# Moving turned probabilities through DRAM: scratch row layout, copy-back DMA and its semaphore count

A Trainium2 kernel in raw Bass, reviewed for correctness before it was run.

## The reference

~~~python
import numpy as np
import jax
import jax.numpy as jnp
def _softmax(x, axis=-1):
    return jax.nn.softmax(x, axis=axis)
def _gelu(x):
    return jax.nn.gelu(x, approximate=True)
def _silu(x):
    return jax.nn.silu(x)
def _sigmoid(x):
    return jax.nn.sigmoid(x)
def _layernorm(x, axis=-1, eps=1e-05):
    m = jnp.mean(x, axis=axis, keepdims=True)
    v = jnp.var(x, axis=axis, keepdims=True)
    return (x - m) / jnp.sqrt(v + eps)
def _scatter_add(tgt, idx, src, axis=0):
    return tgt.at[idx].add(src)
def _segment_sum(src, seg, n):
    return jax.ops.segment_sum(src, seg, n)
kernel_name = 'mk_seq_postln_d1_jaxref_r8_41ce86'
def setup_inputs(seed: int=0):
    np.random.seed(seed)
    _w = jnp.asarray
    def _L0_attn_setup():
        import jax, jax.numpy as jnp
        import numpy as np
        HEADS = 16
        DIM_HEAD = 64
        B, T, C = (4, 256, 128)
        def apply_rope(x):
            d = x.shape[-1]
            seq_len = x.shape[1]
            inv_freq = 1.0 / 10000.0 ** (jnp.arange(0, d, 2, dtype=jnp.float32) / d)
            pos = jnp.arange(seq_len, dtype=jnp.float32)
            ang = pos[:, None] * inv_freq[None, :]
            sin = jnp.sin(ang)[None]
            cos = jnp.cos(ang)[None]
            x1, x2 = (x[..., 0::2], x[..., 1::2])
            rot = jnp.stack([x1 * cos - x2 * sin, x1 * sin + x2 * cos], axis=-1)
            return rot.reshape(x.shape)
        key = jax.random.key(seed)
        ks = jax.random.split(key, 6)
        inner = HEADS * DIM_HEAD
        w = 0.02
        return {'x': jax.random.normal(ks[0], (B, T, C), dtype=jnp.float32), 'Wq': jax.random.normal(ks[1], (C, inner), dtype=jnp.float32) * w, 'Wk': jax.random.normal(ks[2], (C, inner), dtype=jnp.float32) * w, 'Wv': jax.random.normal(ks[3], (C, inner), dtype=jnp.float32) * w, 'Wo': jax.random.normal(ks[4], (inner, C), dtype=jnp.float32) * w, 'bo': jnp.zeros((C,), dtype=jnp.float32)}
    _L0_attn_in = _L0_attn_setup()
    def _L0_ffn_setup():
        import jax, jax.numpy as jnp
        import numpy as np
        B, S, H, E, K, I = (4, 256, 128, 8, 2, 512)
        GATE_EPS = 1e-06
        LN_EPS = 1e-05
        key = jax.random.key(seed)
        k0, k1, k2, k3 = jax.random.split(key, 4)
        x = jax.random.normal(k0, (B, S, H), jnp.float32)
        gate_w = jax.random.normal(k1, (E, H), jnp.float32) * np.float32(np.sqrt(2.0 / (H + E)))
        expert_bias = jnp.zeros((E,), jnp.float32)
        w_up = jax.random.normal(k2, (E, I, H), jnp.float32) * np.float32(np.sqrt(2.0 / (H + I)))
        w_down = jax.random.normal(k3, (E, H, I), jnp.float32) * np.float32(np.sqrt(2.0 / (H + I)))
        return {'x': x, 'gate_w': gate_w, 'expert_bias': expert_bias, 'w_up': w_up, 'w_down': w_down}
    _L0_ffn_in = _L0_ffn_setup()
    _d = {'L0_attn_x': _L0_attn_in['x'], 'L0_attn_Wq': _L0_attn_in['Wq'], 'L0_attn_Wk': _L0_attn_in['Wk'], 'L0_attn_Wv': _L0_attn_in['Wv'], 'L0_attn_Wo': _L0_attn_in['Wo'], 'L0_attn_bo': _L0_attn_in['bo'], 'L0_ffn_gate_w': _L0_ffn_in['gate_w'], 'L0_ffn_expert_bias': _L0_ffn_in['expert_bias'], 'L0_ffn_w_up': _L0_ffn_in['w_up'], 'L0_ffn_w_down': _L0_ffn_in['w_down']}
    _x0 = _d['L0_attn_x']
    _d['L0_attn_x'] = jax.random.normal(jax.random.fold_in(jax.random.key(seed), 1), (8, 512, 128), dtype=_x0.dtype)
    del _x0
    return _d
def reference(L0_attn_x, L0_attn_Wq, L0_attn_Wk, L0_attn_Wv, L0_attn_Wo, L0_attn_bo, L0_ffn_gate_w, L0_ffn_expert_bias, L0_ffn_w_up, L0_ffn_w_down):
    def _L0_attn_ref(x, Wq, Wk, Wv, Wo, bo):
        import jax, jax.numpy as jnp
        import numpy as np
        HEADS = 16
        DIM_HEAD = 64
        B, T, C = (4, 256, 128)
        def apply_rope(x):
            d = x.shape[-1]
            seq_len = x.shape[1]
            inv_freq = 1.0 / 10000.0 ** (jnp.arange(0, d, 2, dtype=jnp.float32) / d)
            pos = jnp.arange(seq_len, dtype=jnp.float32)
            ang = pos[:, None] * inv_freq[None, :]
            sin = jnp.sin(ang)[None]
            cos = jnp.cos(ang)[None]
            x1, x2 = (x[..., 0::2], x[..., 1::2])
            rot = jnp.stack([x1 * cos - x2 * sin, x1 * sin + x2 * cos], axis=-1)
            return rot.reshape(x.shape)
        b, t, c = x.shape
        h, d = (HEADS, DIM_HEAD)
        scale = d ** (-0.5)
        def split_heads(z):
            return z.reshape(b, t, h, d).transpose(0, 2, 1, 3).reshape(b * h, t, d)
        q = split_heads(x @ Wq)
        k = split_heads(x @ Wk)
        v = split_heads(x @ Wv)
        q = apply_rope(q)
        k = apply_rope(k)
        sim = jnp.einsum('bid,bjd->bij', q, k) * scale
        causal = jnp.tril(jnp.ones((t, t), dtype=bool))
        sim = jnp.where(causal[None], sim, -jnp.inf)
        attn = jax.nn.softmax(sim, axis=-1)
        out = jnp.einsum('bij,bjd->bid', attn, v)
        out = out.reshape(b, h, t, d).transpose(0, 2, 1, 3).reshape(b, t, h * d)
        return out @ Wo + bo
    def _L0_ffn_ref(x, gate_w, expert_bias, w_up, w_down):
        import jax, jax.numpy as jnp
        import numpy as np
        B, S, H, E, K, I = (4, 256, 128, 8, 2, 512)
        GATE_EPS = 1e-06
        LN_EPS = 1e-05
        logits = jnp.einsum('bsh,eh->bse', x, gate_w) + expert_bias
        weights = jax.nn.softmax(logits, axis=-1)
        top_w, top_i = jax.lax.top_k(weights, K)
        top_w = top_w / (jnp.sum(top_w, axis=-1, keepdims=True) + GATE_EPS)
        sparse_w = jnp.sum(jax.nn.one_hot(top_i, E, dtype=weights.dtype) * top_w[..., None], axis=-2)
        out = jnp.zeros_like(x)
        for e in range(E):
            h = jax.nn.gelu(jnp.einsum('bsh,ih->bsi', x, w_up[e]), approximate=False)
            y = jnp.einsum('bsi,hi->bsh', h, w_down[e])
            out = out + sparse_w[..., e:e + 1] * y
        mu = jnp.mean(out, axis=-1, keepdims=True)
        var = jnp.mean(jnp.square(out - mu), axis=-1, keepdims=True)
        out = (out - mu) * jax.lax.rsqrt(var + LN_EPS)
        return out + x
    x = L0_attn_x
    x = _layernorm(x + _L0_attn_ref(x, L0_attn_Wq, L0_attn_Wk, L0_attn_Wv, L0_attn_Wo, L0_attn_bo), axis=-1)
    x = _layernorm(x + _L0_ffn_ref(x, L0_ffn_gate_w, L0_ffn_expert_bias, L0_ffn_w_up, L0_ffn_w_down), axis=-1)
    return x
_drawn_inputs = setup_inputs
def setup_inputs(seed=0):
    import zlib
    import numpy as np
    out = dict(_drawn_inputs(seed))
    spreads = {'L0_attn_bo': (0.0, 0.1), 'L0_ffn_expert_bias': (0.0, 0.1)}
    factors = {'L0_attn_Wq': 8.0, 'L0_attn_Wk': 8.0}
    for name, (base, spread) in spreads.items():
        noise = np.random.default_rng([zlib.crc32(name.encode()), seed]).standard_normal(out[name].shape)
        drawn = base * np.exp(spread * noise) if base else spread * noise
        out[name] = jnp.asarray(drawn.astype(out[name].dtype))
    for name, factor in factors.items():
        out[name] = (out[name] * factor).astype(out[name].dtype)
    return out
~~~

## The kernel before

This version passed the check below.

Parts that the change does not touch are left out, as marked.

~~~python
import concourse.bass as bass
from concourse import mybir
from contextlib import ExitStack
from itertools import accumulate
F32 = mybir.dt.float32
F32R = mybir.dt.float32r
ALU = mybir.AluOpType
ACT = mybir.ActivationFunctionType
AX = mybir.AxisListType
P = 128
B, T, C = 8, 512, 128
D = 64
HEADS = 16
PAIRS = HEADS // 2
E, I = 8, 512
QB = T // P
NT = B * QB
IB = I // P
UNITS = B * PAIRS
BLK = 2 * QB
ORDER = [(0, 3), (1, 3), (0, 2), (1, 2), (0, 0), (1, 0), (0, 1), (1, 1)]
GROUPS = [[3], [2, 0], [1]]
FIRST_OF = [0, 2, 6]
DONE_BY = [2, 6, 8]
PLAIN = 2
SWAPPED = 2 * 16
SQ = 32
LANES = P // SQ
LOADED = LANES * 16
VS = 4
VBLOCKS = B * PAIRS // VS * QB
K = 2
def tiles_begun(batches):
    return (batches * T * K + E * (P - 1)) // P
TILES = tiles_begun(B)
TABLE = TILES + -TILES % 4
REGION = B * T + P
SPARE = E * REGION
Y0 = 2 * E * P
SPARES = SPARE + (E - 1) * P
XT, GROUP = 20, 4
HEAD, FRONT = B // 4, B // 2
KNOWN = B - 2
EARLY = (FRONT * T * K - E * (P - 1)) // P
EARLY -= EARLY % GROUP
PARTS = ((0, QB // 2), (QB // 2, QB))
CLASSES = B - FRONT + 1 + len(PARTS)
AB_SEGMENTS, LATE_SEGMENTS = 2 * E, CLASSES * E
COMPLETE = [EARLY + E] * HEAD + [tiles_begun(max(FRONT, b + 1)) for b in range(HEAD, B - 1)]
PART_COMPLETE = [TILES - (QB - end) * K for first, end in PARTS]
DIRECT = 3
FIRST_DIRECT, LAST_ROWS = TILES - DIRECT, (PARTS[-1][1] - PARTS[-1][0]) * P
LAST_ROW = Y0 + (B * T - LAST_ROWS) * K
assert FIRST_DIRECT >= PART_COMPLETE[-2]
BIG = 2.0 ** 20
ROW = C + 2
LN_EPS = 1e-5
SEED, LOGITS_READ, SHIFTED, CHOSEN, RANKS_READ, SLOTS, ROUTE = 5, 6, 8, 19, 24, 32, 32
HIGH_AT, SPLIT_AT = 1, 4
STATS_AT, NORM_AT, TURN_AT, LOGITS_AT, PICK_AT, CHOOSE_AT, RANK_AT, PLACE_AT = 1, 2, 3, 4, 5, 6, 7, 0
HEAD_AT, FRONT_AT = (HEAD + 1) * PAIRS, (FRONT + 1) * PAIRS
SUMS_AT, REST_AT, NEXT_AT = FRONT_AT + 4, FRONT_AT + 5, FRONT_AT + PAIRS + 1
EARLY_AT, TABLE_AT = FRONT_AT + 6, FRONT_AT + PAIRS
BIAS_AT = 6
UP_AT = {58: (4,), 59: (5,), 60: (0, 1), 61: (2, 3), 62: (6, 7)}
POOL_SET = 11
MAGIC = 1.5 * 2.0 ** 23
STEPS_AT, STEPS_SET = 12, 4 + 2 * CLASSES + 1
COUNTED_HEAD, COUNTED_FRONT, COUNTED_EARLY, COUNTED_REST, COUNTED_NEXT = 8, 20, 31, 45, (52, 59)
I32 = mybir.dt.int32
BF16 = mybir.dt.bfloat16
LAST_TURN, LAST_LOGITS, LAST_EXP, LAST_RANK, LAST_TABLE, LAST_SENDS = 3, 4, 5, 7, 11, 7
LAST_COPY, LAST_PADS = 11, {21: (0, 1, 2, 3), 22: (4, 5), 23: (6, 7)}
LOAD_AT = {51: (0, 1), 58: (2, 3), 66: (4,)}
SUM_AT = {42: 0, 43: 1, 50: 2, 52: 3, 58: 4, 61: 5, 69: 6}
ADD_AT = {47: 0, 49: 1, 55: 2, 57: 3, 64: 4, 66: 5}
ROOTS_AT = {45: 0, 53: 1, 62: 2}
REFINE_AT = {46: 0, 54: 1, 63: 2}
FACTORS_AT = {54: (0, HEAD), 63: (HEAD, FRONT)}
MEET_AT, CLEAR_AT = 58, 20
NORM2_AT = {58 + i: (i // QB, i % QB, i % QB + 1) for i in range(HEAD * QB)}
NORM2_AT.update({67 + i: (HEAD, i, i + 1) for i in range(QB // 2)})
POOL_NORMS, LAST_NORMS = (0, 0, 0, 1, 1, 1, 0, 0), QB - PARTS[1][0]
AHEAD, XLEAD, W_LOADS = GROUP, 4, 18
EXPERTS_AT = {W_LOADS - AHEAD + 4 * i: (W_LOADS + 8 * i, min(W_LOADS + 8 * i + 8, TILES)) for i in range((TILES - W_LOADS + 7) // 8)}
EARLY_PLACES_AT = {50: (0, 8), 52: (8, 16), 54: (16, EARLY)}
EARLY_NUMBERS_AT = {51: (0, 8), 53: (8, 16), 55: (16, W_LOADS)}
PLACES_AT = {t: (t, min(t + 8, TILES)) for t in range(EARLY, TILES, 8)}
SPACE = 448
WARM = 9
GATE_EPS = 1e-6
ROOT_SEED = float(0x5F3759DF)
NEWTON, STEPS = 3, 4
NEG = -3.0e38
HUGE = 3.0e38
def build_block(nc, xT_h, x_h, wqk_h, wv_h, wo_h, bo_h, cos_h, sin_h, gate_h, ebias_h, wup_h, wdown_h, xrows, yrows, turns, out_h):
    ctx = ExitStack()
    with ctx:
        def sb(name, shape, dtype=F32):
            return ctx.enter_context(nc.sbuf_tensor(name, shape, dtype))
        def in_turn(first, then):
            with ExitStack() as attention_only:
                held = [attention_only.enter_context(nc.sbuf_tensor(*of)) for of in first]
            return held, sb(*then)
        def ps(name, shape=(P, 512)):
            return ctx.enter_context(nc.psum_tensor(name, list(shape), F32))
        def sem(name):
            return ctx.enter_context(nc.semaphore(name))
        ident = sb("ident", [P, P])
        causal = sb("causal", [P, T])
        cos_t = sb("cos_t", [P, T])
        sin_t = sb("sin_t", [P, T])
        bo_t = sb("bo_t", [P, C])
        gate_t = sb("gate_t", [P, E])
        ebias_t = sb("ebias_t", [P, E])
        order = sb("order", [P, E])
        before_t = sb("before_t", [P, P], BF16)
        ones_t = sb("ones_t", [P, P], BF16)
        row_id = sb("row_id", [P, NT, K], I32)
        tile_col, late_col, row_col = (sb(n, [P, 1]) for n in ("tile_col", "late_col", "row_col"))
        region_late = sb("region_late", [P, E])
        expert_step = sb("expert_step", [P, LATE_SEGMENTS + 1])
        eps_t, eps_sum, eps_half = (sb(n, [P, 1]) for n in ("eps_t", "eps_sum", "eps_half"))
        warm = sb("warm", [P, 1])
        region = sb("region", [P, E])
        pad_rows = sb("pad_rows", [P, ROW + 2 * E - 1])
        x_acc = sb("x_acc", [P, NT, C])
        x_next = sb("x_next", [P, T])
        x_hi, x_lo = ([sb(f"{n}{i}", [P, T], F32R) for i in range(2)] for n in ("x_hi", "x_lo"))
        wqk = sb("wqk", [P, PAIRS // 2, 2, 4 * P], F32R)
        wv_parts = sb("wv_parts", [P, 2, PAIRS * P], F32R)
        wo = [sb(f"wo{i}", [P, C]) for i in range(2)]
        qk = [sb(f"qk{i}", [P, 2, T]) for i in range(2)]
        qT, kT = ([qk[i][:, which, :] for i in range(2)] for which in range(2))
        shared = sb("shared", [P, 3 * QB * VS * P + PAIRS * P])
        V = [shared[:, i * QB * VS * P:(i + 1) * QB * VS * P].rearrange("p (b n) -> p b n", b=QB) for i in (1, 0)]
        wup = shared[:, QB * VS * P:QB * VS * P + E * I]
        wv = shared[:, 2 * QB * VS * P:2 * QB * VS * P + PAIRS * P]
        turning = shared[:, 2 * QB * VS * P + PAIRS * P:2 * QB * VS * P + PAIRS * P + 4 * T].rearrange("p (i t) -> p i t", t=T)
        q_cos, q_rot, k_rot, k_even = (turning[:, i, :] for i in range(4))
        qk_rot = turning[:, 1:3, :]
        PT = [sb(f"PT{i}", [P, T // SQ, 2 * QB, SQ]) for i in range(2)]
        OT = [sb(f"OT{i}", [P, T]) for i in range(2)]
        Sm_of = {3: sb("Sm3", [P, 2, T]), 2: sb("Sm2", [P, 2, 3 * P]), 0: sb("Sm0", [P, 2, P]), 1: sb("Sm1", [P, 2, 2 * P])}
        Sm = [Sm_of[qb][:, h, :] for h, qb in ORDER]
        (Pr_all, turned_pr, k_odd), f_acc = in_turn(
            [("Pr_all", [P, QB * (QB + 1) * P], F32), ("turned_pr", [P, LANES, 2 * QB, SQ], F32), ("k_odd", [P, T], F32)],
            ("f_acc", [P, NT, C], F32))
        k_cos = [k_even, k_odd[:, :]]
        ends = list(accumulate((qb + 1) * P for h, qb in ORDER))
        Pr = [Pr_all[:, end - (qb + 1) * P:end] for end, (h, qb) in zip(ends, ORDER)]
        nmax = sb("nmax", [P, BLK])
        rsum = [sb(f"rsum{i}", [P, BLK]) for i in range(2)]
        rinv = sb("rinv", [P, BLK])
        st = sb("st", [P, QB, 6])
        mv = sb("mv", [P, QB, 2])
        rstd, var_eps, root_t = (sb(n, [P, QB]) for n in ("rstd", "var_eps", "root_t"))
        half_bits = sb("half_bits", [P, QB], I32)
        x1T = sb("x1T", [P, T])
        x_first = x1T
        lg, wt, w2, slots_f = (sb(n, [P, QB, E]) for n in ("lg", "wt", "w2", "slots_f"))
        cc = sb("cc", [P, QB, E], BF16)
        chosen = sb("chosen", [P, K, QB, E])
        placed = sb("placed", [P, K, QB, E])
        m1, m2, s1, den = (sb(n, [P, QB]) for n in ("m1", "m2", "s1", "den"))
        best = sb("best", [P, K, QB])
        before_n = sb("before_n", [P, QB + 1, E])
        next_row = before_n[:, 0, :]
        slot_f = sb("slot_f", [P, K, QB])
        slot = [sb(f"slot{i}", [P, K, QB], I32) for i in range(2)]
        pay = [sb(f"pay{i}", [P, QB, K, ROW]) for i in range(2)]
        count, counted_t = sb("count", [P, len(PARTS), E]), sb("counted_t", [P, E])
        head, full, used, later, part = (sb(n, [P, E]) for n in ("head", "full", "used", "later", "part"))
        begun_all = sb("begun_all", [P, CLASSES, E])
        begun = [begun_all[:, i, :] for i in range(CLASSES)]
        left = sb("left", [P, E + 1])
        sums = [sb(f"sums{i}", [P, LATE_SEGMENTS + LATE_SEGMENTS + 1]) for i in range(2)]
        starts = sb("starts", [P, LATE_SEGMENTS + 1])
        starts_ab = sb("starts_ab", [P, AB_SEGMENTS + 1])
# ... lines 180 to 200 left out
        ROOTS = [[(0, 0, HEAD)], [(0, HEAD, FRONT), (1, 0, HEAD)], [(0, FRONT, KNOWN), (1, HEAD, FRONT)],
# ... lines 202 to 222 left out
        SB = [S_all[:, i, :] for i in range(4)]
        TB = ps("TB", (P, 2, 512))
        AO = ps("AO", (P, 2, 512))
        AB, OB = AO[:, 0, :], AO[:, 1, :]
# ... lines 227 to 241 left out
        def pt_block_rows(p, qb):
            return PT[p][:, LANES * qb:LANES * qb + LANES, 0:2 * qb + 2, :].rearrange("k a c s -> k c a s")
        def pt_rows(p, h, kb):
            return PT[p][:, LANES * kb:, 2 * kb + h, :]
        XB, HB, FB = [AB[:, 0:P], TB[:, 1, 0:P]], SB[0:3], [OB[:, 0:C], TB[:, 0, 0:C]]
        consts_in, rope_in, w0_in = sem("consts_in"), sem("rope_in"), sem("w0_in")
# ... lines 248 to 264 left out
        y_read = sem("y_read")
        turned, stored, turns_in = sem("turned"), sem("stored"), sem("turns_in")
        transposed = sem("transposed")
        pt_ready = sem("pt_ready")
        pv_done = sem("pv_done")
        o_ready = sem("o_ready")
        y_done = sem("y_done")
        x_set = sem("x_set")
        chain = sem("chain")
        direct_ready = sem("direct_ready")
        roots_known, inverted_known = sem("roots_known"), sem("inverted_known")
        cleared, token_found, met = sem("cleared"), sem("token_found"), sem("met")
        tokens_set = sem("tokens_set")
        routed = sem("routed")
        refined, x1_ready = sem("refined"), sem("x1_ready")
        pay_copied, x1_kept = sem("pay_copied"), sem("x1_kept")
        x1_tr, x1T_ready = sem("x1_tr"), sem("x1T_ready")
        logits_done = sem("logits_done")
        gate_exp = sem("gate_exp")
        ranked = sem("ranked")
        rows_sent = [sem(f"rows_sent{i}") for i in range(3)]
        pad_set, pads_ready, pads_sent = sem("pad_set"), sem("pads_ready"), sem("pads_sent")
        spare_sent = sem("spare_sent")
        tables_ready = sem("tables_ready")
        steps_set = sem("steps_set")
        places_ready, places_turned = sem("places_ready"), sem("places_turned")
        w_in = sem("w_in")
        xt_in = [sem(f"xt_in{i}") for i in range(XT)]
        x_tr, xT_ready = sem("x_tr"), sem("xT_ready")
        up_done, gelu_done = sem("up_done"), sem("gelu_done")
        w_tile_in = [sem(f"w_tile_in{i}") for i in range(AHEAD)]
        w_ready = sem("w_ready")
        down_done, y_ready = sem("down_done"), sem("y_ready")
        y_turn = sem("y_turn")
        ys_sent = [sem(f"ys_sent{i}") for i in range(XT)]
        y_in = [sem(f"y_in{i}") for i in range(B - 1)]
        y_last_in = [sem(f"y_last_in{i}") for i in range(QB)]
        summed, last_summed, spaced = sem("summed"), sem("last_summed"), sem("spaced")
        counted = sem("counted")
        gathered1, gathered2 = sem("gathered1"), sem("gathered2")
        var1, var2, root1, root2 = (sem(n) for n in ("var1", "var2", "root1", "root2"))
        inverted1, inverted2 = sem("inverted1"), sem("inverted2")
        added, factors_ready, normed2 = sem("added"), sem("factors_ready"), sem("normed2")
        last_normed, end_normed = sem("last_normed"), sem("end_normed")
        out_sent = sem("out_sent")
        def pad_row(i):
            return pad_rows[:, i:i + ROW]
        def x_tile(b, i):
            return x_acc[:, bass.ds(b * QB + i, 1), :].rearrange("p a c -> p (a c)")
        def y_buf(b):
            flat = PT[b // 4][:, :, :, :].rearrange("p t c s -> p (t c s)")
            n = QB * K * C
            return flat[:, (b % 4) * n:(b % 4 + 1) * n].rearrange("p (t c) -> p t c", t=QB)
        block = ctx.enter_context(nc.Block())
        def wait(eng, semaphore, count):
            if not isinstance(count, int) or count > 0:
                eng.wait_ge(semaphore, count)
        def last_batch(batch):
            return batch == B - 1
        def attention_units(emit):
            for u in range(UNITS):
                emit(u, u % 2, u % PAIRS, u // PAIRS, u == 0, u == UNITS - 1)
        def tiles(eng, emit, late=None):
            for t in range(TILES):
                if t == EARLY and late is not None:
                    late()
                emit(t, t % XT, t == 0, t == TILES - 1)
        def values(engine, table, at, n, limit):
            return nc.values_load_multi_w_load_instructions(table[0:1, bass.ds(at, n)], engines=[engine], min_val=0, max_val=limit)[1]
        def sent(b):
            return rows_sent[2] if b >= KNOWN else rows_sent[b % 2]
        def route_bank(b):
            return SB[3]
        def factors_of(b):
            return b // 2 + 1 if b < KNOWN else b - KNOWN + KNOWN // 2 + 1
        ZERO = LATE_SEGMENTS
        def lengths(i):
            return sums[0][:, ZERO + 1 + E * i:ZERO + 1 + E * i + E]
        def prefix(engine, done, n, dst):
            src = 0
            for k in (1, 2, 4, 8, 16, 32):
                if k < n:
                    out = dst[:, 0:n + 1] if 2 * k >= n else sums[1 - src][:, ZERO:ZERO + n + 1]
                    done(engine.tensor_tensor(out, sums[src][:, ZERO:ZERO + n + 1], sums[src][:, ZERO - k:ZERO + n + 1 - k], ALU.add))
                    src = 1 - src
        @block.sync
        def _(sp):
            def attention_loads(u, p, n, batch, first, last):
                if first:
                    sp.dma_start(x_first[:, :], xT_h[:, 0:T]).then_inc(x0_in, 16)
                    sp.dma_start(cos_t[:, :], cos_h).then_inc(rope_in, 16)
                    sp.dma_start(w_stage[0][:, 2 * P:4 * P], wqk_h[:, 2 * P:4 * P]).then_inc(wqk_in[0], 16)
                    sp.dma_start(sin_t[:, :], sin_h).then_inc(rope_in, 16)
                    sp.dma_start(wv, wv_h).then_inc(wv_in, 16)
                    for i in range(1, PAIRS // 2):
                        sp.dma_start(w_stage[i][:, :], wqk_h[:, i * 4 * P:(i + 1) * 4 * P]).then_inc(wqk_in[i], 16)
                    for dst, src in ((bo_t, bo_h), (gate_t, gate_h), (ebias_t, ebias_h)):
                        sp.dma_start(dst[:, :], src).then_inc(consts_in, 16)
                if n == 0 and not last_batch(batch):
                    wait(sp, x_high, batch)
                    wait(sp, x_split, batch)
                    if batch == 1:
                        sp.wait_ge(v_proj, 3 * QB)
                    sp.dma_start(x_next[:, :], xT_h[:, bass.ds(batch * T + T, T)]).then_inc(x_next_in, 16)
                wait(sp, y_done, u - 1)
                sp.dma_start(wo[p][:, :], wo_h[bass.ds((u % PAIRS) * P, P), :]).then_inc(wo_in[p], 16)
                if first:
                    load_x(0)
                if n == 2 and not last_batch(batch):
                    load_x(batch + 1)
                if 1 <= u < 1 + E:
                    e = u - 1
                    sp.dma_start(wdown[:, e * IB:e * IB + IB, :], wdown_h[:, e * IB:e * IB + IB, :]).then_inc(w_in, 16)
                    sp.wait_ge(pad_set, 2)
                    sp.dma_start(xrows[SPARE + e * P:SPARE + e * P + P, :], pad_row(E + e)).then_inc(spare_sent, 16)
                if n == TURN_AT and batch > 0:
                    copy_rows(batch - 1)
                if u == CLEAR_AT:
                    for i in range(LAST_ROWS * K // P):
                        sp.dma_start(yrows[LAST_ROW + i * P:LAST_ROW + i * P + P, :], pad_rows[:, 0:C]).then_inc(cleared, 16)
                if u in EARLY_PLACES_AT:
                    sp.wait_ge(tables_ready, 1)
                    load_places(*EARLY_PLACES_AT[u])
                if u in EARLY_NUMBERS_AT:
                    of = EARLY_NUMBERS_AT[u]
                    experts.extend(values(mybir.EngineType.SP, tile_expert, of[0], of[1] - of[0], E - 1))
                if not last:
                    store_turned(u, p)
                if first:
                    load_turned(u, p)
                if u + 2 < UNITS:
                    swap(u + 2, p)
                if not first and not last:
                    load_turned(u, p)
                if u in UP_AT:
                    sp.wait_ge(maxed, BLK * u + DONE_BY[0])
                    if 0 in UP_AT[u]:
                        sp.wait_ge(pv_done, UNITS - VS)
                    if 4 in UP_AT[u]:
                        sp.wait_ge(wv_split, 2)
                    if 6 in UP_AT[u]:
                        sp.wait_ge(q_ready, UNITS)
                    load_up(UP_AT[u][0])
                    sp.wait_ge(maxed, BLK * u + BLK)
                    for e in UP_AT[u][1:]:
                        load_up(e)
            rows, experts = [], []
            def store_turned(u, p):
                sp.wait_ge(turned, 2 * u + 2)
                wait(sp, turns_in, LOADED * (u - 1))
                sp.dma_start(turns[p * P:p * P + P, :], turned_pr[:, :, :, :].rearrange("p b c s -> p (b c s)")).then_inc(stored, 16)
            def load_turned(u, p):
                sp.wait_ge(stored, 16 * (u + 1))
                wait(sp, pv_done, u - 1)
                squares = turns[p * P:p * P + P, :].rearrange("(a r) (b n) -> b r a n", r=SQ, b=LANES)
                for b in range(LANES):
                    sp.dma_start(PT[p][SQ * b:SQ * b + SQ, LANES * (QB - 1):, :, :].rearrange("k a c s -> k a (c s)"),
                                 squares[b]).then_inc(turns_in, 16)
            def swap(u, p):
                sp.wait_ge(k_read, u + 1)
                sp.wait_ge(q_read, u + 1)
                wait(sp, scored, BLK * (u - 1))
                sp.dma_start(qk[p][0:P:2, :, :], qk_rot[1:P:2, :, :]).then_inc(swapped, 16)
                sp.dma_start(qk[p][1:P:2, :, :], qk_rot[0:P:2, :, :]).then_inc(swapped, 16)
            def load_places(first, end):
                rows.extend(values(mybir.EngineType.SP, tile_row, first, end - first, SPARES))
            def load_x(b):
                rows = x_h.rearrange("(t p) c -> p t c", p=P)
                sp.dma_start(x_acc[:, b * QB:b * QB + QB, :], rows[:, b * QB:b * QB + QB, :]).then_inc(x_in, 16)
            def load_up(e):
                sp.dma_start(wup[:, e * I:e * I + I], wup_h[:, e * I:e * I + I]).then_inc(w_in, 16)
            def copy_rows(b):
                sp.wait_ge(x1_ready, (QB + 1) * (b + 1))
                sp.dma_start(pay[b % 2][:, :, 1, 0:C], pay[b % 2][:, :, 0, 0:C]).then_inc(pay_copied, 16)
                sp.dma_start(x_acc[:, b * QB:b * QB + QB, :], pay[b % 2][:, :, 0, 0:C]).then_inc(x1_kept, 16)
            attention_units(attention_loads)
            for i in range(2):
                sp.wait_ge(rows_sent[i], 16 * QB * K * KNOWN // 2)
            sp.wait_ge(spare_sent, 16 * E)
            sp.wait_ge(tables_ready, 1)
            def load_y(b):
                for t in range(COMPLETE[b] - XT, COMPLETE[b]):
                    sp.wait_ge(ys_sent[t % XT], 16 * (t // XT + 1))
                y_v = yrows[Y0:Y0 + B * T * K, :].rearrange("(t p k) c -> p t (k c)", p=P, k=K)
                sp.dma_start(y_buf(b), y_v[:, QB * b:QB * b + QB, :]).then_inc(y_in[b], 16)
            def load_last(part):
                b, complete = B - 1, min(PART_COMPLETE[part], FIRST_DIRECT)
                for t in range(complete - XT, complete):
                    sp.wait_ge(ys_sent[t % XT], 16 * (t // XT + 1))
                y_v = yrows[Y0:Y0 + B * T * K, :].rearrange("(t p k) c -> p t (k c)", p=P, k=K)
                first, end = PARTS[part]
                sp.dma_start(y_buf(b)[:, first:end, :], y_v[:, QB * b + first:QB * b + end, :]).then_inc(y_last_in[part], 16)
            def send_pad(e):
                if e == 0:
                    sp.wait_ge(pads_ready, 1)
                    pads[:] = values(mybir.EngineType.SP, pad_at, 0, E, SPARE)
                sp.dma_start(xrows[bass.ds(pads[e], P), :], pad_row(e)).then_inc(pads_sent, 16)
            pads = [None] * E
            def last_rows():
                sp.wait_ge(rows_sent[2], 16 * QB * K * (B - KNOWN))
                sp.wait_ge(pads_sent, 16 * E)
            def load_rows(t, s):
                if t == 8:
                    sp.wait_ge(scored, BLK * UNITS)
                    sp.wait_ge(k_ready, UNITS)
                    sp.wait_ge(q_read, UNITS)
                if t == XT - 3:
                    sp.wait_ge(pv_done, UNITS)
                wait(sp, x_tr, t - XT + 1)
                wait(sp, ys_sent[s], 16 * (t // XT))
                sp.dma_start(xt[s], xrows[bass.ds(rows[t], P), :]).then_inc(xt_in[s], 16)
            def load_weights(t):
                if t == 2:
                    sp.wait_ge(scored, BLK * (UNITS - 1))
                wait(sp, up_done, t - AHEAD + 1)
                sp.dma_start(w_tile[t % AHEAD][:, :], wup_h[:, bass.ds(experts[t] * I, I)]).then_inc(w_tile_in[t % AHEAD], 16)
            for t in range(TILES):
                if t == EARLY:
                    sp.wait_ge(tables_ready, 2)
                if t in PLACES_AT:
                    load_places(*PLACES_AT[t])
                if XLEAD <= t < W_LOADS + XLEAD:
                    load_weights(t - XLEAD)
                if t == EARLY:
                    last_rows()
                load_rows(t, t % XT)
                if t == LAST_COPY:
                    copy_rows(B - 1)
                for e in LAST_PADS.get(t, ()):
                    send_pad(e)
                for b in LOAD_AT.get(t, ()):
                    load_y(b)
            load_y(KNOWN - 1)
            out_v = out_h.rearrange("(t p) c -> p t c", p=P)
            def send_out(b):
                sp.wait_ge(normed2, b + 1)
                wait(sp, last_normed, sum(POOL_NORMS[:b + 1]))
                sp.dma_start(out_v[:, QB * b:QB * b + QB, :], f_acc[:, QB * b:QB * b + QB, :]).then_inc(out_sent, 16)
            send_out(0)
            load_y(KNOWN)
            sp.wait_ge(y_in[KNOWN], 16)
            for b in range(1, HEAD):
                send_out(b)
            load_last(0)
            load_last(1)
            for b in range(HEAD, B - 1):
                send_out(b)
            half = NT - LAST_NORMS
            sp.wait_ge(normed2, B)
            sp.dma_start(out_v[:, NT - QB:half, :], f_acc[:, NT - QB:half, :]).then_inc(out_sent, 16)
            sp.wait_ge(end_normed, 1)
            sp.dma_start(out_v[:, half:NT, :], f_acc[:, half:NT, :]).then_inc(out_sent, 16)
            sp.wait_ge(out_sent, 16 * (B + 1))
        @block.gpsimd
        def _(pool):
            nc.gpsimd.memset(ident[:, :], 0.0).then_inc(pool_set, 1)
            nc.gpsimd.memset(causal[:, :], 0.0).then_inc(pool_set, 1)
            nc.gpsimd.iota(order[:, :], pattern=[[-1, E]], base=E, channel_multiplier=0,
                           allow_small_or_imprecise_dtypes=True).then_inc(pool_set, 1)
            nc.gpsimd.memset(pad_rows[:, 0:C + 1], 0.0).then_inc(pad_set, 1)
            nc.gpsimd.iota(pad_rows[:, C + 1:ROW + 2 * E - 1].bitcast(I32), pattern=[[P, 2 * E]], base=0,
                           channel_multiplier=1).then_inc(pad_set, 1)
            nc.gpsimd.memset(before_t[:, :], 1.0).then_inc(pool_set, 1)
            nc.gpsimd.memset(ones_t[:, :], 1.0).then_inc(pool_set, 1)
            for dst, pattern, first, step in (
                    (row_id[:, :, :], [[K * P, NT], [1, K]], Y0, K),
                    (next_row, [[REGION, E]], 0, 0), (region[:, :], [[REGION, E]], 0, 0)):
                nc.gpsimd.iota(dst, pattern=pattern, base=first, channel_multiplier=step,
                               allow_small_or_imprecise_dtypes=True).then_inc(pool_set, 1)
            pool.wait_ge(pool_set, 8)
            nc.gpsimd.affine_select(out=before_t[:, :], in_=before_t[:, :], compare_op=ALU.is_gt, fill=0.0,
                                    base=0, pattern=[[1, P]], channel_multiplier=-1).then_inc(pool_set, 1)
            nc.gpsimd.affine_select(out=ident[:, :], in_=ident[:, :], compare_op=ALU.not_equal, fill=1.0,
                                    base=0, pattern=[[-1, P]], channel_multiplier=1).then_inc(pool_set, 1)
            nc.gpsimd.affine_select(out=causal[:, T - P:T], in_=causal[:, T - P:T], compare_op=ALU.is_ge, fill=NEG,
                                    base=0, pattern=[[-1, P]], channel_multiplier=1).then_inc(pool_set, 1)
            def rotate_q(u, p):
                pool.wait_ge(swapped, SWAPPED * (2 * u + 1 if u < PLAIN else u + PLAIN + 1))
                nc.gpsimd.tensor_tensor(qT[p][:, :], q_cos, qT[p][:, :], ALU.add).then_inc(q_ready, 1)
            def turn_k(u):
                pool.wait_ge(k_kept, u - PLAIN + 1)
                nc.gpsimd.tensor_tensor(k_rot, k_cos[u % 2], sin_t[:, :], ALU.mult)
                nc.gpsimd.tensor_tensor(k_cos[u % 2], k_cos[u % 2], cos_t[:, :], ALU.mult).then_inc(k_read, 1)
            def rotate_k(u, p):
                pool.wait_ge(swapped, SWAPPED * (u + PLAIN + 1))
                nc.gpsimd.tensor_tensor(kT[p][:, :], k_cos[p], kT[p][:, :], ALU.add).then_inc(k_ready, 1)
            def split_weights(i):
                pool.wait_ge(wqk_in[i], 16)
                if i == 0:
                    pool.wait_ge(w0_in, 16)
                nc.gpsimd.tensor_copy(wqk[:, i, 0, :], w_stage[i][:, :]).then_inc(w_high, 1)
                pool.wait_ge(w_high, i + 1)
                nc.gpsimd.tensor_tensor(wqk[:, i, 1, :], w_stage[i][:, :], wqk[:, i, 0, :], ALU.subtract).then_inc(w_split, 1)
            def split_values(i):
                half = slice(i * VS * P, (i + 1) * VS * P)
                pool.wait_ge(wv_in, 16)
                nc.gpsimd.tensor_copy(wv_parts[:, 0, half], wv[:, half]).then_inc(wv_high, 1)
                pool.wait_ge(wv_high, i + 1)
                nc.gpsimd.tensor_tensor(wv_parts[:, 1, half], wv[:, half], wv_parts[:, 0, half], ALU.subtract).then_inc(wv_split, 1)
            def norm_tile(b, i):
                if i == 0:
                    pool.wait_ge(refined, NEWTON * STEPS * (b + 1))
                    wait(pool, rows_sent[b % 2], 16 * QB * K * (b // 2))
                nc.gpsimd.tensor_scalar(pay[b % 2][:, i, 0, 0:C], x_acc[:, b * QB + i, :], mv[:, i, 0:1], rstd[:, i:i + 1],
                                        ALU.subtract, ALU.mult).then_inc(x1_ready, 1)
            def name_rows(b):
                nc.gpsimd.tensor_copy(pay[b % 2][:, :, :, C + 1].bitcast(I32), row_id[:, b * QB:b * QB + QB, :]).then_inc(x1_ready, 1)
            def norm_half(b, half):
# ... lines 573 to 757 left out
        def _(pe):
# ... lines 759 to 844 left out
            def attend(u, p):
                pe.wait_ge(v_ready, QB * (u // VS + 1))
                pe.wait_ge(turns_in, LOADED * (u + 1))
                if u < UNITS - 1:
                    pe.wait_ge(k_kept, min(u + 2, UNITS - PLAIN))
                    if u + 3 >= UNITS:
                        pe.wait_ge(y_read, 2 * (u - 1) + 1)
                for kb in reversed(range(QB)):
# ... lines 853 to 856 left out
                    for h in range(2):
                        to = o_bank(u)[D * h:D * h + D, kb * P:T].rearrange("d (t s) -> d t s", s=SQ)
                        last = nc.tensor.matmul(to, V[u // VS % 2][:, kb, u % VS * P + D * h:u % VS * P + D * h + D],
                                                pt_rows(p, h, kb), start=(kb == QB - 1), stop=(kb == 0),
# ... lines 861 to 904 left out
            def warm_up():
                pe.wait_ge(zeros_set, 1)
                zeros = PT[0][:, 0, 0:LANES, :].rearrange("k c s -> k (c s)")
                for i in range(WARM):
                    nc.tensor.matmul(SB[0][:, 0:P], zeros, zeros, start=True, stop=True)
# ... lines 910 to 1057 left out
        def _(act):
# ... lines 1059 to 1078 left out
            def copy_pt(u, p, group):
# ... lines 1080 to 1083 left out
                for qb, blocks in turn_blocks(group):
                    n = len(blocks) * P
                    last = nc.scalar.activation(pt_block_rows(p, qb), source[:, at:at + n].rearrange("k (c a s) -> k c a s", a=LANES, s=SQ), ACT.Copy)
                    at += n
                last.then_inc(pt_ready, 1)
# ... lines 1089 to 1219 left out
        def _(dve):
# ... lines 1221 to 1242 left out
            def turn(u, h):
                dve.wait_ge(exped, BLK * u + h + 1)
                wait(dve, stored, 16 * u)
                nc.vector.transpose(turned_pr[:, :, h:2 * QB:2, :].rearrange("p b k s -> p k b s"),
                                    Pr[h].rearrange("p (k b s) -> p k b s", b=LANES, s=SQ)).then_inc(turned, 1)
            def first_k():
                dve.wait_ge(k_proj, 1)
# ... lines 1250 to 1446 left out
            def attention(u, p, n, batch, first, last):
                if first:
                    nc.vector.memset(PT[0][:, 0, 0:LANES, :], 0.0).then_inc(zeros_set, 1)
                    dve.wait_ge(rope_in, 16 * 2)
                    rope_q(0)
# ... lines 1452 to 1502 left out
            def copy_last():
# ... lines 1504 to 1508 left out
                dve.wait_ge(pv_done, u - 1)
                nc.vector.tensor_copy(pt_block_rows(1, QB - 1), turn_banks(u, 0).rearrange("k (c a s) -> k c a s", a=LANES, s=SQ)).then_inc(turns_in, LOADED)
            attention_units(attention)
            copy_last()
# ... lines 1513 to 1705 left out
def rope_tables():
# ... lines 1707 to 1710 left out
    cos = np.tile(np.repeat(np.cos(ang), 2, axis=0), (2, 1))
    sin = np.tile((np.sin(ang)[:, None, :] * sign[::-1]).reshape(D, T), (2, 1))
    return np.ascontiguousarray(cos, np.float32), np.ascontiguousarray(sin, np.float32)
def kernel(**inputs):
# ... lines 1715 to 1737 left out
    args = [nc.dram_tensor(k, v.shape, mybir.dt.from_np(v.dtype), kind="ExternalInput").ap() for k, v in arrays.items()]
    args.append(nc.dram_tensor("xrows", (SPARES + P, ROW), F32, kind="Internal").ap())
    args.append(nc.dram_tensor("yrows", (Y0 + B * T * K, C), F32, kind="Internal").ap())
    args.append(nc.dram_tensor("turns", (2 * P, 2 * T), F32, kind="Internal").ap())
    out = nc.dram_tensor("out_0", (B * T, C), F32, kind="ExternalOutput").ap()
# ... lines 1743 to 1746 left out
~~~

## The change

The probabilities of the widest query block are turned in 32x32 squares by VectorE and pass through the DRAM scratch `turns`, so that each square lands on its key partitions in `PT`. The change interleaves the scratch rows as `(r a)`, which lets the copy back be expressed as one three-dimensional DRAM pattern. One DMA per unit then replaces four quadrant DMAs, and `LOADED` falls from 64 to 16. The aim is less issue work on the SP queue with the same data in `PT`.

~~~diff
--- before.py
+++ after.py
@@ -25,9 +25,9 @@
 PLAIN = 2
 SWAPPED = 2 * 16
 SQ = 32
 LANES = P // SQ
-LOADED = LANES * 16
+LOADED = 16
 VS = 4
 VBLOCKS = B * PAIRS // VS * QB
 K = 2
 def tiles_begun(batches):
@@ -411,16 +411,15 @@
             rows, experts = [], []
             def store_turned(u, p):
                 sp.wait_ge(turned, 2 * u + 2)
                 wait(sp, turns_in, LOADED * (u - 1))
-                sp.dma_start(turns[p * P:p * P + P, :], turned_pr[:, :, :, :].rearrange("p b c s -> p (b c s)")).then_inc(stored, 16)
+                sp.dma_start(turns[p * P:p * P + P, :].rearrange("(r a) n -> a r n", a=LANES),
+                             turned_pr[:, :, :, :].rearrange("p b c s -> p (b c s)")).then_inc(stored, 16)
             def load_turned(u, p):
                 sp.wait_ge(stored, 16 * (u + 1))
                 wait(sp, pv_done, u - 1)
-                squares = turns[p * P:p * P + P, :].rearrange("(a r) (b n) -> b r a n", r=SQ, b=LANES)
-                for b in range(LANES):
-                    sp.dma_start(PT[p][SQ * b:SQ * b + SQ, LANES * (QB - 1):, :, :].rearrange("k a c s -> k a (c s)"),
-                                 squares[b]).then_inc(turns_in, 16)
+                squares = turns[p * P:p * P + P, :].rearrange("(r a) (b n) -> b (r a) n", a=LANES, b=LANES)
+                sp.dma_start(PT[p][:, LANES * (QB - 1):, :, :].rearrange("k a c s -> k (a c s)"), squares).then_inc(turns_in, 16)
             def swap(u, p):
                 sp.wait_ge(k_read, u + 1)
                 sp.wait_ge(q_read, u + 1)
                 wait(sp, scored, BLK * (u - 1))
~~~

## The check

The check is the build for the chip, then a run in the instruction-level simulator with its race detector on. The run must end, and the outputs must be finite and agree with the reference within bounds. The ways it can end:

A. it passes
B. a data race: two accesses to the same memory (SBUF, PSUM or DRAM) that nothing orders, a PSUM bank conflict among them
C. a semaphore race: a wait that different increments can meet, or an increment or clear that is not ordered with a wait and can change what the wait sees
D. deadlock or hang: instructions wait on each other for ever, whether the build finds the cycle, the simulator stops, or the run times out
E. NaN or inf turns up in an output or on the way
F. wrong values: finite, but they differ from the reference by more than the check allows
G. a read of memory that was never written or still holds another tile's data, or an access out of bounds
H. the build refuses the kernel: no space, an operand or instruction that the hardware rules do not allow, or a check of the builder such as low-precision accumulation
I. the chip stops the program with an error

## The review, before the run

**Layout of the store.** `turn` leaves key `32b+r` and query `32a+s` of block `k`, head `h`, at partition `32a+r`, free index `(b, c=2k+h, s)` of `turned_pr`. The source is `[128, 1024]`. The target `"(r a) n -> a r n"` is `[4, 32, 1024]`. In element order, source partition `32a+r` goes to scratch row `4r+a`. Both sides hold 131072 elements.

**Layout of the load.** The source `"(r a) (b n) -> b (r a) n"` is `[4, 128, 256]`, and `r` and `a` merge because their strides are 4096 and 1024. Its flat index is `b*32768 + (4r+a)*256 + n`, which equals `(32b+r)*1024 + a*256 + n`. The destination `PT[p][:, 12:, :, :]` viewed as `k (a c s)` is `[128, 1024]`, so the value lands at partition `32b+r`, query square `12+a`, offset `n=(c s)`. The old quadrant loop put it in the same place. The slice covers all of `c` and `s`, so the merge is legal.

**Shapes.** This place deserves the least trust. The two sides of each DMA agree in element count and order but not in shape: `[4,32,1024]` against `[128,1024]`, and `[4,128,256]` against `[128,1024]`. Every other visible DMA has equal shapes. A builder that demands equal shapes refuses this. So does one that refines both sides to common dims and allows only three, because the load would need `[4,32,4,256]`.

In favour, each pattern alone has at most three dims. Splitting only the destination row gives `[128,4,256]` against `[4,128,256]`, with equal 1 KiB runs. The Trainium skill's page "DMA: Bandwidth & Descriptors" describes the engine split from each side's own slowest dim and reports transfers whose sides were split differently. It also advises blocking on the DRAM side. The SBUF sides keep the partition in dim 0 alone, so the mis-addressing of a later partition step does not arise.

**Engine split.** By the same page k divides both outer sizes, 4 and 128, so k is 4. Each engine gets one `a` or `b` block on the DRAM side and the matching 32 partitions. That is consistent, though narrower than before.

**Counts on `turns_in`.** Loads for units 0 to 62 add 16 each, giving 1008. `copy_last` adds `LOADED`, giving 1024. `attend` waits for `LOADED * (u + 1)`, which is 1024 at u=63. `store_turned` waits for `LOADED * (u - 1)`, meaning loads through u-2, the last reader of that half of `turns`. Every visible use of `LOADED` is symbolic and scales together.

**Mixed increments.** Load u+1 can start only after `stored` reaches `16*(u+2)`. Store u+1 was queued on SP behind load u, and both use the same number of engines. The ordering is the same as in the passing version. The final VectorE increment keeps its old waits.

**Buffers.**
- `turned_pr`: `turn` waits for `stored` at `16*u` before overwriting it. Safe.
- `turns`: the load waits for `stored` at `16*(u+1)`, and the two halves `p` are disjoint. Safe.
- `PT[p]`: the load waits for `pv_done` at `u-1`, so unit u-2 has been consumed. The written region is the union of the four old ones. The start-up zeros lie in squares 0, outside 12 to 15. Safe.
- Uninitialised reads: the store fills all 128 rows by 1024 columns, and the load reads exactly those. None.
- `last` still skips both store and load at u=63.

**Deadlock.** No wait was added or moved, and SP issues in the same order. A slower DMA only delays.

**Numerics.** The same float32 bytes are copied, with no cast.

Chances: A 66%, B 4%, C 4%, D 3%, E 1%, F 5%, G 2%, H 14%, I 1%.

Forecast: A

## The result

The version failed with a semaphore race.

~~~text
SemaphoreRace: SP (I-87) increments semaphore 138:turns_in from 16 to 32 and is not ordered after PE (I-4379)'s wait for it >= 16, which can be met by SP (I-69) (incremented it to 16) and also by this update: on hardware the wait may pass after either.
~~~

## The repair

A later version passed the same check. Against the failing version:

~~~diff
--- before.py
+++ after.py
@@ -410,18 +410,19 @@
                         load_up(e)
             rows, experts = [], []
             def store_turned(u, p):
                 sp.wait_ge(turned, 2 * u + 2)
                 wait(sp, turns_in, LOADED * (u - 1))
                 sp.dma_start(turns[p * P:p * P + P, :].rearrange("(r a) n -> a r n", a=LANES),
                              turned_pr[:, :, :, :].rearrange("p b c s -> p (b c s)")).then_inc(stored, 16)
             def load_turned(u, p):
                 sp.wait_ge(stored, 16 * (u + 1))
+                wait(sp, turns_in, LOADED * u)
                 wait(sp, pv_done, u - 1)
                 squares = turns[p * P:p * P + P, :].rearrange("(r a) (b n) -> b (r a) n", a=LANES, b=LANES)
                 sp.dma_start(PT[p][:, LANES * (QB - 1):, :, :].rearrange("k a c s -> k (a c s)"), squares).then_inc(turns_in, 16)
             def swap(u, p):
                 sp.wait_ge(k_read, u + 1)
                 sp.wait_ge(q_read, u + 1)
                 wait(sp, scored, BLK * (u - 1))
                 sp.dma_start(qk[p][0:P:2, :, :], qk_rot[1:P:2, :, :]).then_inc(swapped, 16)
                 sp.dma_start(qk[p][1:P:2, :, :], qk_rot[0:P:2, :, :]).then_inc(swapped, 16)
~~~

## Why

**The lines.** All unit loads share the semaphore `turns_in`. After the change each unit load adds 16 to it with one DMA, and PE waits for `LOADED * (u + 1)`. Several waits hold back load u. The two that concern the loads and stores themselves do not wait for load u-1 to land:

- `wait(sp, turns_in, LOADED * (u - 1))` in `store_turned` asks only for the total of the loads up to u-2.
- `sp.wait_ge(stored, 16 * (u + 1))` in `load_turned` counts stores, not loads.

**The first trips.**
1. At u=0, SP issues store 0, waits for `stored` at 16 and issues load 0. That is the first increment of `turns_in`, to 16, so it is SP (I-69).
2. PE's `attend` for u=0 waits for `LOADED * 1`, which is 16. This is the wait the message names.
3. At u=1 the `turns_in` wait has count 0 and the helper `wait` emits nothing. SP issues store 1, then `swap(3, 1)`, then waits for `stored` at 32. `wait(sp, pv_done, u - 1)` also has count 0 and vanishes. SP then issues load 1, the second increment, "from 16 to 32": SP (I-87).

No SP wait on `turns_in` or `pv_done` stands between load 0's completion or PE's wait and load 1's increment, and the tool found no order through the other waits. The 16 that PE waits for could be made up from either load. The same gap recurs at later trips: at u=2 the store waits for 16, which load 0 alone can supply, while PE's wait for unit 1 is for 32. The tool printed only the first case.

**Why the earlier version could pass.** It had the same waits, so the waits alone do not explain the difference. A likely account uses the engine rule in the Trainium skill's page "DMA: Bandwidth & Descriptors". In the old code the store was `[128, 1024]` on both sides and each load had 32 outermost on both sides, so all ran on 16 engines. Store u sat behind load u-1 on SP. A full count on `stored` then meant that all 16 engines had passed load u-1, because the increment is a strongly ordered write.

In the new code the outer sizes are 4 and 128, which gives 4 engines for store and load. A store that uses 4 engines vouches for no more than those 4.

**The repair.** One line removes the fault: `wait(sp, turns_in, LOADED * u)` in `load_turned`. When SP issues load u, loads 0 to u-1 are the only ones issued, and their total is at most 16u. The wait therefore passes only when all of them have landed. PE's wait for `LOADED * u` is then already met without load u, so the new increment cannot be mistaken for an old one. At u=0 the count is 0 and nothing is emitted. This is a real order between loads and cures the ambiguity. It does not make SP wait for PE.

The interleaved scratch rows, the single load, `LOADED = 16` and the pattern shapes are unchanged in the version that passed. The check accepted their shapes and values. The final `then_inc(turns_in, LOADED)` in `copy_last` was also left alone.

**Not settled.** Nothing printed shows how the checker orders DMAs of one queue, or with how many engines it counted these. If both DMAs use the same four engines, the page's rule would still order load 0 before store 1's completion, and the checker did not order the two increments of `turns_in` by that. Another reading is that it compares single updates with the threshold: one increment of 16 meets a wait for 16 alone, where four were needed for 64. No run separates the two.

## On a chip

By the Trainium skill's page "DMA: Bandwidth & Descriptors", harm is possible if load 1 is issued while load 0 is in flight: with 4 engines each load posts 12 of its 16 at once, so two loads give 24, and PE could pass its wait for 16 and read `PT[0]` before the squares land. If store and load run on the same four engines, the strongly ordered semaphore write would prevent that overlap, so harm in this kernel is not shown; no chip run is printed.

## The review in hindsight

The step that failed is under "Mixed increments": "Store u+1 was queued on SP behind load u, and both use the same number of engines. The ordering is the same as in the passing version." It let a full `stored` stand for a landed load and assumed that the check would accept that order because the earlier version had passed.

Two paragraphs earlier the review had worked out that k fell to 4, "though narrower than before", without asking what ordering the 16-engine split had supplied.

Writing out the waits for u=1 shows the gap. `LOADED * (u - 1)` and `pv_done` at `u - 1` are both 0 and emit nothing, so of the waits on `turns_in`, `pv_done` and `stored` only `stored` at 32 is left. No SP line waits for `turns_in` at 16 before the second increment of `turns_in`, while PE waits for exactly 16. The review found the right place and totals but gave C only 4%. Its largest single doubt, 14% on H, went to pattern shapes, which the later passing version kept.

## What to carry to other kernels

When DMAs that share a semaphore are merged or reshaped, list every wait that truly holds back the next DMA on that semaphore, with real numbers for the first two trips, where a count of zero may emit no wait at all. Let the issuer wait for the full count of the previous DMA before issuing the next, or give each in-flight slot its own semaphore. Do not lean on a later DMA's completion in the same queue: for a DMA issued from SP or ACT, a change of the outermost dim can change how many engines it uses, and its semaphore speaks only for those engines.
